# A change to a kernel

A Trainium2 kernel in raw Bass. Each change is traced through the code before it is run; then its result is given, and at the end why.

## The inputs

From the reference program:

~~~python
kernel_name = 'mk_dlrm_tower_d1_rec_r8_98f66c'
~~~

The reference program's inputs, by name, type and shape:

~~~text
r_dense_t: float32 [512, 256]
ids: int32 [512, 26]
tbl_0: float32 [1000, 64]
tbl_1: float32 [1250, 64]
tbl_2: float32 [1000, 64]
tbl_3: float32 [1250, 64]
tbl_4: float32 [125000, 64]
tbl_5: float32 [1250, 64]
tbl_6: float32 [1250, 64]
tbl_7: float32 [125000, 64]
tbl_8: float32 [125000, 64]
tbl_9: float32 [1250, 64]
tbl_10: float32 [1000, 64]
tbl_11: float32 [12500, 64]
tbl_12: float32 [1000, 64]
tbl_13: float32 [1250, 64]
tbl_14: float32 [1000, 64]
tbl_15: float32 [1250, 64]
tbl_16: float32 [1250, 64]
tbl_17: float32 [12500, 64]
tbl_18: float32 [1250, 64]
tbl_19: float32 [1250, 64]
tbl_20: float32 [1250, 64]
tbl_21: float32 [1000, 64]
tbl_22: float32 [1250, 64]
tbl_23: float32 [1000, 64]
tbl_24: float32 [1250, 64]
tbl_25: float32 [1000, 64]
W_top1: float32 [768, 512]
b_top1: float32 [512]
W_top2: float32 [512, 256]
b_top2: float32 [256]
W_top3: float32 [256, 1]
L0_rec_Wd: float32 [128, 256]
L0_rec_gd: float32 [128]
L0_rec_bd: float32 [128]
L0_rec_Ws: float32 [128, 64]
L0_rec_gs: float32 [128]
L0_rec_bs: float32 [128]
L0_rec_Wsi: float32 [32, 26]
L0_rec_gsi: float32 [32]
L0_rec_bsi: float32 [32]
L0_rec_Wl: float32 [512, 528]
L0_rec_gl: float32 [512]
L0_rec_bl: float32 [512]
~~~

## The kernel

This version passes the check below. Parts that the changes do not touch are left out, as marked.

~~~python
from contextlib import ExitStack
import numpy as np
import concourse.bass as bass
from concourse import mybir
B = 512
NF = 26
D = 64
E = 128
P = 32
MAXD, USED = 512, 384
DD = 256
H1, H2 = 512, 256
EPS = 1e-5
BT = 128
ROUNDS = B // BT
TILES = BT * NF // 128
STARTS = [0, 4, 8, 10, 14, 18, 20, 24, TILES]
GROUPS = len(STARTS) - 1
GT = 4
BANK_B = 16
BANKS = BT // BANK_B
PATTERN = 13
HALF = 64
BLK = 4
CHUNKS = 5
QUARTERS = 4
ZB = BT // QUARTERS
ZS = BANK_B // QUARTERS
Z_COPIES = ((0, 3), (3, 6), (6, BANKS))
Z_LAST = {stop - 1: n for n, (start, stop) in enumerate(Z_COPIES)}
SUMS = P + 2
TOPK = (USED + DD) // 128
MIX = 1
PAIR = 4
STEPS = ROUNDS * GROUPS
LAST = ROUNDS - 1
SQUARES = [(jb, ib) for jb in range(P // 8) for ib in range(jb, P // 8)]
Z_AT = [SQUARES.index((jb, jb)) - jb for jb in range(P // 8)]
Z_ORDER = 3, 2, "sums", 1, 0
Z_PARTS = len(Z_ORDER)
Z_READY = 5, 5, 4, 4, 3
TURN_Z = {GROUPS + 3: Z_ORDER[:3], GROUPS + 4: Z_ORDER[3:]}
TURN_PAIRS = GROUPS + 5
TURNS = (4,), (0, 1, 2, 3)
LATE_TURNS = (4,), (2, 3), (0, 1)
LAYER1, LAYER2 = GROUPS + 5, GROUPS + 6
LAYERS = (4, 2), (3, 0, 1)
FIRST, FINAL = LATE_TURNS[0][0], LATE_TURNS[-1][-1]
STATS = GROUPS + 6
TURN_L = GROUPS + 8
TOP1 = {GROUPS + 9: (0, 1), GROUPS + 10: (2, 3)}
RELU1 = GROUPS + 10
TOP2 = GROUPS + 11
EARLY_OUT = BT * (LAST - 1)
OUT_STEP = STEPS - 4
POOL_SCALES = STEPS - 4, STEPS - 3, STEPS - 2
WARM = ()
QUIET = ()
def group_tiles(q):
    return list(range(STARTS[q], STARTS[q + 1]))
def bank_parts(m):
    n = BANK_B // 2
    mm, base = m % (BANKS // 2), PATTERN * (m // (BANKS // 2))
    parts = []
    for tt in range(n * NF * mm // HALF, (n * NF * (mm + 1) - 1) // HALF + 1):
        first, last = HALF * tt // NF, (HALF * tt + HALF - 1) // NF
        lo, hi = max(first, n * mm), min(last, n * mm + n - 1)
        parts.append((base + tt, tt, P * (lo - n * mm), P * (hi + 1 - n * mm), lo - first, hi + 1 - first))
    return parts
def last_bank(q):
    return max(m for m in range(BANKS) if any(p[0] in group_tiles(q) for p in bank_parts(m)))
assert all(bank_parts(m)[-1][0] in group_tiles(m) for m in range(BANKS))
VEC = {}
# ... lines 74 to 77 left out
NVEC = sum(n for _, n in VEC.values())
def dlrm_tower(nc, tbl, ids, base, ident, vecs, bs_row, ws_t, wsi_rows, places, slots, dense_t, wd_t, wl_chunks, picks, w1, w2, out):
    fp32, i32 = mybir.dt.float32, mybir.dt.int32
    ALU, ACT, AX = mybir.AluOpType, mybir.ActivationFunctionType, mybir.AxisListType
    ctx = ExitStack()
    with ctx:
        def sb(name, shape, dt=fp32):
            return ctx.enter_context(nc.sbuf_tensor(name, shape, dt))
        def ps(name, shape):
            return ctx.enter_context(nc.psum_tensor(name, shape, fp32))
        def sem(name):
            return ctx.enter_context(nc.semaphore(name))
        idx = sb("idx", [128, ROUNDS * TILES], i32)
        idx_base = sb("idx_base", [128, ROUNDS * TILES], i32)
        identity = sb("identity", [128, 128])
# ... lines 93 to 102 left out
        dense = sb("dense", [128, DD // 128, B])
        wd = sb("wd", [128, DD // 128, E])
# ... lines 105 to 113 left out
        def col(name, k=0, n=1):
            at = VEC[name][0] + k
            return vec[:, at:at + n]
        xn = sb("xn", [128, ROUNDS, E])
        x_stats = sb("x_stats", [128, ROUNDS, 6])
        x_mean_var = sb("x_mean_var", [128, ROUNDS, 2])
        x_std = sb("x_std", [128, ROUNDS])
        x_rstd = sb("x_rstd", [128, ROUNDS])
        x_t = sb("x_t", [128, B])
        emb = sb("emb", [128, TILES, D])
        emb_t = sb("emb_t", [128, 2, GT // 2, 128])
        u_sq = sb("u_sq", [128, 2, GT, E])
        u_var = sb("u_var", [128, 2, GT])
        u_std = sb("u_std", [128, 2, GT])
        u_rstd = sb("u_rstd", [128, 2, GT])
        u_norm = sb("u_norm", [128, TILES, E])
        y = sb("y", [128, 2, BANK_B, P])
        y_sq = sb("y_sq", [128, 2, BANK_B, P])
        y_var = sb("y_var", [128, 2, BANK_B])
        y_std = sb("y_std", [128, 2, BANK_B])
        y_rstd = sb("y_rstd", [128, 2, BANK_B])
        x_sum = sb("x_sum", [128, ROUNDS, 2])
        rows = sb("rows", [128, BT, P + 2])
        z_raw = sb("z_raw", [128, ZB, P + 1])
        z = sb("z", [128, CHUNKS * 128])
        z_t = sb("z_t", [128, CHUNKS, BT])
        stats = sb("stats", [128, 6])
        mean_var = sb("mean_var", [128, 2])
        carrier = sb("carrier", [128, 1])
        l_std = sb("l_std", [128, 1])
# ... lines 144 to 148 left out
        h2 = sb("h2", [128, H2 // 128, B])
        y_out = sb("y_out", [1, B])
        ps_u = ps("ps_u", [128, 2, 2, GT, E])
        ps_y = ps("ps_y", [128, 2, 512])
        ps_z = ps("ps_z", [128, 512])
        ps_p = ps("ps_p", [128, 512])
        ids_in, base_in, ident_in, vec_in, bs_in = (sem(n) for n in ("ids_in", "base_in", "ident_in", "vec_in", "bs_in"))
        ws_in, wsi_in, dense_in, wd_in = (sem(n) for n in ("ws_in", "wsi_in", "dense_in", "wd_in"))
        wl_in, pick_in, w1_in, w2_in = (sem(n) for n in ("wl_in", "pick_in", "w1_in", "w2_in"))
# ... lines 158 to 165 left out
        x_mm, x_stat, x_aggr, x_root, x_inv, x_norm, x_tr, x_ready = (
            sem(n) for n in ("x_mm", "x_stat", "x_aggr", "x_root", "x_inv", "x_norm", "x_tr", "x_ready"))
        emb_turned, emb_copied = sem("emb_turned"), sem("emb_copied")
        u_mm, u_squared, u_root, u_inv, u_scaled = (
            sem(n) for n in ("u_mm", "u_squared", "u_root", "u_inv", "u_scaled"))
        y_mm, y_shifted, y_squared, y_summed, y_root, y_inv, y_scaled = (
            sem(n) for n in ("y_mm", "y_shifted", "y_squared", "y_summed", "y_root", "y_inv", "y_scaled"))
# ... lines 173 to 176 left out
        h1_mm, h1_ready, h2_mm, h2_ready, out_mm, out_copied, stored = (
            sem(n) for n in ("h1_mm", "h1_ready", "h2_mm", "h2_ready", "out_mm", "out_copied", "stored"))
        rows_scaled = sem("rows_scaled")
# ... lines 180 to 182 left out
        h2_part = [sem(f"h2_part{c}") for c in range(H2 // 128)]
        def wait(eng, s, n):
            if n > 0:
                eng.wait_ge(s, n)
        def live(g):
            return 0 <= g < STEPS
        def round_at(s, lag):
            r = (s - lag) // GROUPS
            return r if (s - lag) % GROUPS == 0 and 0 <= r < LAST else None
        def due(s, lag):
            return round_at(s, lag) is not None
        def due_of(s, table):
            return [(round_at(s, lag), what) for lag, what in table.items() if due(s, lag)]
        def z_copy_of(m):
            return next(n for n, (start, stop) in enumerate(Z_COPIES) if start <= m < stop)
        def z_cols(slot):
            at = (P + 1) * (slot - ZS * Z_COPIES[z_copy_of(slot // ZS)][0])
            return slice(at, at + P + 1)
        def z_rows(jb):
            whole = z[:, :]
            return bass.AP(whole.tensor, whole.offset + 64 * Z_AT[jb], [list(whole.ap[0]), [8, 8], [64, P // 8], [1, 8]])
        def z_of_sums():
            whole = z[:, :]
            at = 64 * SQUARES.index((2, 2)) + 32
            return bass.AP(whole.tensor, whole.offset + at, [list(whole.ap[0]), [128, 2], [8, 4], [1, 4]])
        U00, U01, U10, U11 = (ps_u[:, g, k, :, :].rearrange("p k e -> p (k e)") for g in range(2) for k in range(2))
        Y0, Y1 = ps_y[:, 0, :], ps_y[:, 1, :]
        H1_BANKS = U10[:, 0:BT], U11[:, 0:BT], Y0[:, 0:BT], U01[:, 0:BT]
        Z_TURN_BANKS = Y1, ps_z[:, :], Y1
        L_TURN_BANKS = Y1[:, 0:BT], ps_z[:, 0:BT], ps_p[:, 0:BT]
        H2_BANKS = ps_z[:, 0:BT], Y1[:, 0:BT]
        def spare_bank(g):
            return ps_u[:, g % 2, 1, :, :].rearrange("p k e -> p (k e)")
        LAYER_K, DENSE_K = tuple(range(USED // 128)), tuple(range(USED // 128, TOPK))
        block = ctx.enter_context(nc.Block())
        @block.sync
        def _(sp):
            sp.dma_start(idx[:, :], ids).then_inc(ids_in, 16)
            sp.dma_start(idx_base[:, :], base).then_inc(base_in, 16)
            sp.dma_start(ws_raw[:, :], ws_t).then_inc(ws_in, 16)
            sp.dma_start(wsi_raw[:, :, :], wsi_rows).then_inc(wsi_in, 16)
            sp.dma_start(place[:, :, :], places).then_inc(wsi_in, 16)
            sp.dma_start(identity[:, :], ident).then_inc(ident_in, 16)
            sp.dma_start(wd[:, :, :], wd_t).then_inc(wd_in, 16)
            sp.dma_start(dense[:, :, :], dense_t).then_inc(dense_in, 16)
            sp.dma_start(vec[:, :], vecs).then_inc(vec_in, 16)
            sp.dma_start(bs_rep[:, :], bs_row).then_inc(bs_in, 16)
            sp.wait_ge(gathered[0], 16 * len(group_tiles(0)))
            sp.dma_start(pick[:, :, :, :], picks).then_inc(pick_in, 16)
            sp.dma_start(slot[:, :, :], slots).then_inc(slot_in, 16)
            sp.wait_ge(gathered[2], 16 * len(group_tiles(2)))
            sp.dma_start(wl[:, :, :], wl_chunks).then_inc(wl_in, 16)
            sp.wait_ge(gathered[4], 16 * len(group_tiles(4)))
            sp.dma_start(w_top1[:, :, :], w1).then_inc(w1_in, 16)
            sp.wait_ge(gathered[6], 16 * len(group_tiles(6)))
            sp.dma_start(w_top2[:, :, :], w2).then_inc(w2_in, 16)
            sp.wait_ge(out_copied, 3)
            sp.dma_start(out, y_out[:, :]).then_inc(stored, 16)
            sp.wait_ge(stored, 16)
        @block.gpsimd
        def _(pool):
            pool.wait_ge(idx_ready, 1)
            for t in range(ROUNDS):
                for q in range(GROUPS):
                    wait(pool, emb_turned, GROUPS * (t - 1) + q + 1)
                    for k in group_tiles(q):
                        g = TILES * t + k
                        pool.indirect_dma_start(
                            emb[:, k, :], None, tbl, bass.IndirectOffsetOnAxis(ap=idx[:, g:g + 1], axis=0),
                        ).then_inc(gathered[q], 16)
            for g in POOL_SCALES:
                b0 = BANK_B * (g % BANKS)
                pool.wait_ge(y_inv, g + 1)
                pool.wait_ge(z_mm, g + 1 - BANKS)
                nc.gpsimd.tensor_tensor(rows[:, b0:b0 + BANK_B, 2:P + 2], y[:, g % 2, :, :],
                                        y_rstd[:, g % 2, :].unsqueeze(2).broadcast_to([128, BANK_B, P]),
                                        ALU.mult).then_inc(rows_scaled, 1)
        @block.tensor
        def _(pe):
            def project_dense(rounds):
                pe.wait_ge(dense_in, 16)
                pe.wait_ge(wd_in, 16)
                for r in rounds:
                    for k in range(DD // 128):
                        mm = nc.tensor.matmul(ps_p[:, E * r:E * (r + 1)], dense[:, k, BT * r:BT * (r + 1)], wd[:, k, :],
                                              start=(k == 0), stop=(k == DD // 128 - 1))
                if rounds[-1] == LAST:
                    mm.then_inc(x_mm, 1)
            def turn_dense():
                pe.wait_ge(x_norm, 1)
                for r in range(ROUNDS):
                    mm = nc.tensor.transpose(ps_p[:, BT * r:BT * (r + 1)], xn[:, r, :], identity[:, :])
                mm.then_inc(x_tr, 1)
            def bias_row():
                pe.wait_ge(bs_in, 16)
                pe.wait_ge(wsi_step, 3)
                nc.tensor.matmul(ps_z[:, 0:P], bs_rep[:, :], wsi[0:NF, 0, 0, :], start=True, stop=True).then_inc(shift_mm, 1)
            def sum_dense():
                pe.wait_ge(x_ready, 1)
                pe.wait_ge(filled, 2)
                for r in range(ROUNDS):
                    mm = nc.tensor.matmul(ps_p[:, r:r + 1], x_t[:, BT * r:BT * (r + 1)], rows[:, 0, 0:1],
                                          start=True, stop=True)
                mm.then_inc(sx_mm, 1)
            def weights_of_sums(chunks):
                if chunks[0] == 0:
                    pe.wait_ge(sx_ready, 1)
                    pe.wait_ge(wl_in, 16)
                    pe.wait_ge(mix_step, 3 * CHUNKS)
                for c in chunks:
                    nc.tensor.matmul(ps_p[0:SUMS, :], sum_mix[:, c, :], wl[:, c, :], start=(c == 0),
                                     stop=(c == CHUNKS - 1)).then_inc(sum_mm, 1)
            def place_sums(c):
                pe.wait_ge(wl_sum_ready, 1)
                pe.wait_ge(slot_in, 16)
                if c == CHUNKS - 1:
                    pe.wait_ge(wl_scaled, CHUNKS - 1)
                nc.tensor.matmul(ps_p[:, :], slot[:, c - (CHUNKS - 2), :], wl_sum[:, :], start=True,
                                 stop=True).then_inc(placed_mm, 1)
            def turn_gathers(g):
                r, q = divmod(g, GROUPS)
                pe.wait_ge(gathered[q], 16 * len(group_tiles(q)) * (r + 1))
                wait(pe, u_scaled, g - 1)
                wait(pe, emb_copied, g)
                for i, k in enumerate(group_tiles(q)[::2]):
                    mm = nc.tensor.transpose(ps_u[:, g % 2, 0, 2 + i, :],
                                             emb[:, k:k + 2, :].rearrange("p k d -> p (k d)"), identity[:, :])
                mm.then_inc(emb_turned, 1)
            def project(g):
                pe.wait_ge(emb_copied, g + 1)
                if due(g, TURN_PAIRS):
                    pe.wait_ge(zt_copied, len(TURNS) * round_at(g, TURN_PAIRS) + 1)
                for i in range(len(group_tiles(g % GROUPS)) // 2):
                    for half in range(2):
                        rows_of = slice(D * half, D * (half + 1))
                        mm = nc.tensor.matmul(ps_u[:, g % 2, half, i, :], emb_t[rows_of, g % 2, i, :], ws_c[rows_of, :],
                                              start=True, stop=True)
                mm.then_inc(u_mm, 1)
            def mix_features(g):
                pe.wait_ge(u_scaled, g + 1)
                wait(pe, y_shifted, g)
                parts = bank_parts(g % BANKS)
                for n, (tile, tt, lo, hi, b0, b1) in enumerate(parts):
                    for w in range(2):
                        rows_of = slice(HALF * w, HALF * (w + 1))
                        mm = nc.tensor.matmul(ps_y[:, w, lo:hi], u_norm[rows_of, tile, :], wsi[rows_of, tt, b0:b1, :],
                                              start=(n == 0), stop=(n == len(parts) - 1), skip_group_check=True)
                mm.then_inc(y_mm, 1)
            def pairs(g):
                r, m = divmod(g, BANKS)
                if g in POOL_SCALES:
                    pe.wait_ge(rows_scaled, g - POOL_SCALES[0] + 1)
                else:
                    pe.wait_ge(y_scaled, min(g, POOL_SCALES[0]) + 1)
                if m == 0:
                    pe.wait_ge(x_placed, r + 1)
                if m in (start for start, _ in Z_COPIES):
                    wait(pe, z_copied, len(Z_COPIES) * r + z_copy_of(m))
                for b in range(BANK_B * m, BANK_B * (m + 1)):
                    quarter, bb = b % QUARTERS, b // QUARTERS
# ... lines 343 to 345 left out
            def turn_pairs(r, chunks, bank):
                pe.wait_ge(z_ready, Z_PARTS * r + max(Z_READY[c] for c in chunks))
                for i, c in enumerate(chunks):
                    mm = nc.tensor.transpose(bank[:, BT * i:BT * (i + 1)], z[:, 128 * c:128 * (c + 1)], identity[:, :])
                mm.then_inc(z_turned, 1)
            def interaction_layer(r, chunks, bank):
                for c in chunks:
                    if c == FIRST:
                        pe.wait_ge(wl_scaled, CHUNKS)
                    mm = nc.tensor.matmul(bank, z_t[:, c, :], wl[:, c, :], start=(c == FIRST), stop=(c == FINAL))
                if chunks[-1] == FINAL:
                    mm.then_inc(l_mm, 1)
            def turn_layer(r, bank):
                pe.wait_ge(l_scaled, r + 1)
                for c in range(USED // 128):
                    mm = nc.tensor.transpose(bank[:, BT * c:BT * (c + 1)], l_norm[:, 128 * c:128 * (c + 1)], identity[:, :])
                mm.then_inc(l_turned, 1)
            def late_turn_layer():
                for c in range(USED // 128):
                    pe.wait_ge(l_scaled, LAST + c + 1)
                    nc.tensor.transpose(L_TURN_BANKS[c], l_norm[:, 128 * c:128 * (c + 1)], identity[:, :]).then_inc(l_turned, 1)
            def top1(r, chunks):
                if chunks[0] == 0:
# ... lines 369 to 378 left out
            def top2(r):
                pe.wait_ge(w2_in, 16)
                pe.wait_ge(h1_ready, r + 1)
                for c in range(H2 // 128):
                    for k in range(H1 // 128):
                        mm = nc.tensor.matmul(ps_p[:, BT * c:BT * (c + 1)], w_top2[:, k, 128 * c:128 * (c + 1)],
                                              h1[:, k, :], start=(k == 0), stop=(k == H1 // 128 - 1))
                mm.then_inc(h2_mm, 1)
            def last_but_one_top1_dense():
                pe.wait_ge(u_scaled, STEPS - 1)
                pe.wait_ge(w1_in, 16)
                for c in range(H1 // 128):
# ... lines 391 to 395 left out
            def last_but_one_top1(chunks):
                pe.wait_ge(lt_ready, LAST)
                for c in chunks:
                    for k in LAYER_K:
                        mm = nc.tensor.matmul(U00[:, BT * c:BT * (c + 1)], w_top1[:, k, 128 * c:128 * (c + 1)], l_t[:, k, :],
                                              start=False, stop=(k == LAYER_K[-1]), skip_group_check=True)
                if chunks[-1] == H1 // 128 - 1:
                    mm.then_inc(h1_mm, 1)
            def last_but_one_top2():
                pe.wait_ge(w2_in, 16)
                pe.wait_ge(h1_ready, LAST)
                for c in range(H2 // 128):
                    for k in range(H1 // 128):
                        mm = nc.tensor.matmul(U00[:, BT * c:BT * (c + 1)], w_top2[:, k, 128 * c:128 * (c + 1)],
                                              h1[:, k, :], start=(k == 0), stop=(k == H1 // 128 - 1))
                mm.then_inc(h2_mm, 1)
            def late_top1_dense(chunks):
                pe.wait_ge(u_scaled, STEPS)
                if 2 in chunks:
                    pe.wait_ge(y_shifted, STEPS)
# ... lines 416 to 419 left out
            def late_top1():
                for k in LAYER_K:
                    pe.wait_ge(lt_part[k], 1)
                    for c in range(H1 // 128):
                        mm = nc.tensor.matmul(H1_BANKS[c], w_top1[:, k, 128 * c:128 * (c + 1)], l_t[:, k, :], start=False,
                                              stop=(k == LAYER_K[-1]))
                        if k == LAYER_K[-1]:
                            mm.then_inc(late_h1_mm, 1)
            def late_top2():
                for k in range(H1 // 128):
                    pe.wait_ge(h1_part[k], 1)
                    for c in range(H2 // 128):
                        mm = nc.tensor.matmul(H2_BANKS[c], w_top2[:, k, 128 * c:128 * (c + 1)], h1_late[:, k, :],
                                              start=(k == 0), stop=(k == H1 // 128 - 1))
                        if k == H1 // 128 - 1:
                            mm.then_inc(late_h2_mm, 1)
            def output(row, b0, b1):
                for k in range(H2 // 128):
                    mm = nc.tensor.matmul(row, col("w3", k), h2[:, k, b0:b1], start=(k == 0), stop=(k == H2 // 128 - 1))
                mm.then_inc(out_mm, 1)
            def keep_warm(g):
                wait(pe, u_scaled, g - 1)
                nc.tensor.matmul(spare_bank(g), identity[:, :], dense[:, 0, :], start=True, stop=True)
            def stages_ahead_of_projection(s):
                if due(s, TURN_PAIRS):
                    r = round_at(s, TURN_PAIRS)
                    if r > 0:
                        pe.wait_ge(h2_ready, r)
                    else:
                        pe.wait_ge(wl_scaled, CHUNKS)
                    if s == OUT_STEP + 1:
                        pe.wait_ge(out_copied, 1)
                    turn_pairs(r, TURNS[0], spare_bank(s))
                    turn_pairs(r, TURNS[1], ps_p[:, :])
                if due(s, LAYER2):
                    interaction_layer(round_at(s, LAYER2), LAYERS[1], ps_p[:, :])
                if due(s, TURN_L):
                    turn_layer(round_at(s, TURN_L), ps_p[:, :])
                for r, chunks in due_of(s, TOP1):
                    top1(r, chunks)
                if due(s, TOP2):
                    top2(round_at(s, TOP2))
            def stages_behind_mixing(s):
                if due(s, LAYER1):
                    r = round_at(s, LAYER1)
                    pe.wait_ge(zt_copied, len(TURNS) * (r + 1))
                    interaction_layer(r, LAYERS[0], ps_p[:, :])
                if s == 0:
                    project_dense((2, 3))
                    bias_row()
                if s == 1:
                    turn_dense()
                if s == 2:
                    sum_dense()
                if s == 4:
                    weights_of_sums((0, 1))
                if s == 5:
                    weights_of_sums((2, 3))
                if s == 6:
                    weights_of_sums((4,))
                if s == 7:
                    place_sums(3)
                if s == 9:
                    place_sums(4)
                if s == OUT_STEP:
                    pe.wait_ge(h2_ready, LAST - 1)
                    pe.wait_ge(u_scaled, s)
                    output(spare_bank(s + 1)[0:1, EARLY_OUT:2 * EARLY_OUT], 0, EARLY_OUT)
                if s in WARM or s >= GROUPS and s % GROUPS in QUIET:
                    keep_warm(s + 1)
            def step(s):
                turn_gathers(s)
                if live(s - PAIR):
                    pairs(s - PAIR)
                stages_ahead_of_projection(s)
                project(s)
                if live(s - MIX):
                    mix_features(s - MIX)
                stages_behind_mixing(s)
            pe.wait_ge(ident_in, 16)
            pe.wait_ge(ws_step, 3)
            project_dense((0, 1))
            for s in range(STEPS - 2):
                step(s)
            turn_gathers(STEPS - 2)
            pairs(STEPS - 6)
            project(STEPS - 2)
            mix_features(STEPS - 3)
            turn_gathers(STEPS - 1)
            pairs(STEPS - 5)
            project(STEPS - 1)
# ... lines 511 to 536 left out
            last_but_one_top2()
            late_top2()
            pe.wait_ge(h2_ready, LAST)
            output(U00[0:1, BT * (LAST - 1):BT * LAST], EARLY_OUT, BT * LAST)
            for c in range(H2 // 128):
                pe.wait_ge(h2_part[c], 1)
            output(ps_p[0:1, BT * LAST:], BT * LAST, B)
        @block.scalar
        def _(act):
            act.wait_ge(filled, 1)
            nc.scalar.activation(l_std[:, :], eps[:, :], ACT.Sqrt)
            def root_dense():
                act.wait_ge(x_aggr, ROUNDS)
                nc.scalar.activation(x_std[:, :], x_mean_var[:, :, 1], ACT.Sqrt, bias=eps[:, :]).then_inc(x_root, 1)
            def scale_dense():
                act.wait_ge(vec_in, 16)
                act.wait_ge(x_tr, 1)
                nc.scalar.activation(x_t[:, :], ps_p[:, :], ACT.Identity, bias=col("bd"), scale=col("gd")).then_inc(x_ready, 1)
            def copy_bias_row():
                act.wait_ge(shift_mm, 1)
                nc.scalar.copy(shift[:, :, :], ps_z[:, 0:P].unsqueeze(1).broadcast_to([128, BANK_B // 2, P])).then_inc(shift_ready, 1)
            def copy_dense_sums():
                act.wait_ge(sx_mm, 1)
                nc.scalar.copy(x_sum[:, :, 0], ps_p[:, 0:ROUNDS]).then_inc(sx_ready, 1)
            def copy_weights_of_sums():
                act.wait_ge(sum_mm, CHUNKS)
                nc.scalar.copy(wl_sum[:, :], ps_p[0:SUMS, :]).then_inc(wl_sum_ready, 1)
            def copy_gathers(g):
                n = len(group_tiles(g % GROUPS)) // 2
                act.wait_ge(emb_turned, g + 1)
                wait(act, u_mm, g - 1)
                nc.scalar.copy(emb_t[:, g % 2, 0:n, :], ps_u[:, g % 2, 0, 2:2 + n, :]).then_inc(emb_copied, 1)
            def square_u(g):
                act.wait_ge(u_mm, g + 1)
                for k in range(len(group_tiles(g % GROUPS))):
                    a = nc.scalar.activation(u_sq[:, g % 2, k, :], ps_u[:, g % 2, k % 2, k // 2, :], ACT.Square,
                                             accum_out=u_var[:, g % 2, k:k + 1])
                a.then_inc(u_squared, 1)
            def root_u(g):
                n = len(group_tiles(g % GROUPS))
                act.wait_ge(u_squared, g + 1)
                wait(act, u_inv, g - 1)
                nc.scalar.activation(u_std[:, g % 2, 0:n], u_var[:, g % 2, 0:n], ACT.Sqrt, bias=eps[:, :],
                                     scale=1.0 / E).then_inc(u_root, 1)
            def square_y(g):
                act.wait_ge(y_shifted, g + 1)
                wait(act, y_summed, g - 1)
                nc.scalar.activation(y_sq[:, g % 2, :, :], y[:, g % 2, :, :], ACT.Square).then_inc(y_squared, 1)
            def root_y(g):
                act.wait_ge(y_summed, g + 1)
                wait(act, y_inv, g - 1)
                nc.scalar.activation(y_std[:, g % 2, :], y_var[:, g % 2, :], ACT.Sqrt, bias=eps[:, :],
                                     scale=1.0 / P).then_inc(y_root, 1)
            def place_x(r):
                act.wait_ge(x_ready, 1)
                wait(act, z_mm, BANKS * r)
                nc.scalar.copy(rows[:, :, 1].rearrange("e (s q) -> e s q", q=QUARTERS),
                               x_t[:, BT * r:BT * (r + 1)].rearrange("e (q s) -> e s q", q=QUARTERS)).then_inc(x_placed, 1)
            def copy_z(g):
# ... lines 596 to 598 left out
                if n == 0:
                    wait(act, z_ready, Z_PARTS * r)
                slots = slice(ZS * Z_COPIES[n][0], ZS * Z_COPIES[n][1])
                width = (slots.stop - slots.start) * (P + 1)
                nc.scalar.copy(z_raw[:, slots, :], ps_z[:, 0:width].rearrange("p (b j) -> p b j", j=P + 1)).then_inc(z_copied, 1)
            def copy_pairs(r, n, chunks, bank):
                act.wait_ge(z_turned, len(TURNS) * r + n + 1)
                wait(act, l_mm, r)
                width = BT * len(chunks)
                nc.scalar.copy(z_t[:, chunks[0]:chunks[-1] + 1, :],
                               bank[:, 0:width].rearrange("p (k b) -> p k b", b=BT)).then_inc(zt_copied, 1)
            def root_l(r):
                act.wait_ge(l_aggr, r + 1)
                nc.scalar.activation(l_std[:, :], mean_var[:, 1:2], ACT.Sqrt, bias=eps[:, :]).then_inc(l_root, 1)
            def scale_l(r, bank):
                act.wait_ge(l_turned, r + 1)
                wait(act, h1_mm, r)
                for c in range(USED // 128):
                    a = nc.scalar.activation(l_t[:, c, :], bank[:, BT * c:BT * (c + 1)], ACT.Identity, bias=col("bl", c),
                                             scale=col("gl", c))
                a.then_inc(lt_ready, 1)
            def relu1(r, bank=ps_p):
                act.wait_ge(h1_mm, r + 1)
                wait(act, h2_mm, r)
                for c in range(H1 // 128):
                    a = nc.scalar.activation(h1[:, c, :], bank[:, BT * c:BT * (c + 1)], ACT.Relu, bias=col("b1", c))
                a.then_inc(h1_ready, 1)
            def relu2(r, bank=ps_p):
                act.wait_ge(h2_mm, r + 1)
                for c in range(H2 // 128):
                    a = nc.scalar.activation(h2[:, c, BT * r:BT * (r + 1)], bank[:, BT * c:BT * (c + 1)],
                                             ACT.Relu, bias=col("b2", c))
                a.then_inc(h2_ready, 1)
            def late_scale_l(c):
                act.wait_ge(l_turned, LAST + c + 1)
                nc.scalar.activation(l_t[:, c, :], L_TURN_BANKS[c], ACT.Identity, bias=col("bl", c),
                                     scale=col("gl", c)).then_inc(lt_part[c], 1)
            def late_relu1(c):
                act.wait_ge(late_h1_mm, c + 1)
                nc.scalar.activation(h1_late[:, c, :], H1_BANKS[c], ACT.Relu, bias=col("b1", c)).then_inc(h1_part[c], 1)
            def late_relu2(c):
                act.wait_ge(late_h2_mm, c + 1)
                nc.scalar.activation(h2[:, c, BT * LAST:], H2_BANKS[c], ACT.Relu, bias=col("b2", c)).then_inc(h2_part[c], 1)
            def step(s):
                copy_gathers(s)
                if s == OUT_STEP + 1:
                    act.wait_ge(out_mm, 1)
                    nc.scalar.copy(y_out[:, 0:EARLY_OUT], spare_bank(s)[0:1, EARLY_OUT:2 * EARLY_OUT]).then_inc(out_copied, 1)
                if due(s, TURN_PAIRS):
                    r = round_at(s, TURN_PAIRS)
                    copy_pairs(r, 0, TURNS[0], spare_bank(s))
                    copy_pairs(r, 1, TURNS[1], ps_p[:, :])
                if live(s - MIX - 1):
                    square_y(s - MIX - 1)
                if live(s - PAIR) and (s - PAIR) % BANKS in Z_LAST:
                    copy_z(s - PAIR)
                if s % GROUPS == PAIR - 1:
                    place_x(s // GROUPS)
                if due(s, TURN_L):
                    scale_l(round_at(s, TURN_L), ps_p[:, :])
                if due(s, RELU1):
                    relu1(round_at(s, RELU1))
                square_u(s)
                root_u(s)
                if live(s - MIX - 1):
                    root_y(s - MIX - 1)
                if due(s, STATS):
                    root_l(round_at(s, STATS))
                if due(s, TOP2):
                    relu2(round_at(s, TOP2))
                if s == 0:
                    root_dense()
                    copy_bias_row()
                if s == 1:
                    scale_dense()
                if s == 2:
                    copy_dense_sums()
                if s == 6:
                    copy_weights_of_sums()
# ... lines 678 to 699 left out
                copy_pairs(LAST, n, chunks, Z_TURN_BANKS[n])
            root_l(LAST)
            late_scale_l(0)
            late_scale_l(2)
            relu1(LAST - 1, U00)
            late_relu1(0)
            late_relu1(2)
            relu2(LAST - 1, U00)
            late_relu2(0)
            act.wait_ge(out_mm, 3)
            nc.scalar.copy(y_out[:, BT * LAST:], ps_p[0:1, BT * LAST:]).then_inc(out_copied, 1)
        @block.vector
        def _(dve):
            nc.vector.memset(eps[:, :], EPS).then_inc(filled, 1)
            nc.vector.memset(rows[:, :, 0], 1.0).then_inc(filled, 1)
            nc.vector.memset(x_sum[:, :, 1], 1.0).then_inc(filled, 1)
            dve.wait_ge(ids_in, 16)
            dve.wait_ge(base_in, 16)
            nc.vector.tensor_tensor(idx[:, :], idx[:, :], idx_base[:, :], ALU.add).then_inc(idx_ready, 1)
            dve.wait_ge(ws_in, 16)
            nc.vector.tensor_reduce(ws_mean[:, :], ws_raw[:, :], AX.X, ALU.add).then_inc(ws_step, 1)
# ... lines 721 to 724 left out
            def place_wsi():
                dve.wait_ge(wsi_in, 32)
                nc.vector.tensor_reduce(wsi_mean[:, :], wsi_raw[:, :, :], AX.X, ALU.add).then_inc(wsi_step, 1)
                dve.wait_ge(wsi_step, 1)
                nc.vector.scalar_tensor_tensor(wsi_raw[:, :, :], wsi_mean[:, :].unsqueeze(2).broadcast_to([128, PATTERN, P]),
                                               -1.0 / P, wsi_raw[:, :, :], ALU.mult, ALU.add).then_inc(wsi_step, 1)
                dve.wait_ge(wsi_step, 2)
# ... lines 732 to 735 left out
            def norm_dense():
                dve.wait_ge(x_mm, 1)
                for r in range(ROUNDS):
                    nc.vector.bn_stats(x_stats[:, r, :], ps_p[:, E * r:E * (r + 1)]).then_inc(x_stat, 1)
                for r in range(ROUNDS):
                    dve.wait_ge(x_stat, r + 1)
                    nc.vector.bn_aggr(x_mean_var[:, r, :], x_stats[:, r, :]).then_inc(x_aggr, 1)
            def scale_dense():
                dve.wait_ge(x_root, 1)
                nc.vector.reciprocal(x_rstd[:, :], x_std[:, :]).then_inc(x_inv, 1)
                dve.wait_ge(x_inv, 1)
                for r in range(ROUNDS):
# ... lines 748 to 765 left out
            def scale_wl(chunks):
                for c in chunks:
                    dve.wait_ge(sum_mm, c + 1)
                    nc.vector.tensor_scalar(wl[:, c, :], wl[:, c, :], gb[:, 3, c:c + 1], None, ALU.mult).then_inc(wl_scaled, 1)
            def scale_wl_beside_sums(c):
                dve.wait_ge(sum_mm, c + 1)
                dve.wait_ge(placed_mm, c - (CHUNKS - 2) + 1)
                nc.vector.scalar_tensor_tensor(wl[:, c, :], wl[:, c, :], gb[:, 3, c:c + 1], ps_p[:, :], ALU.mult,
                                               ALU.add).then_inc(wl_scaled, 1)
            def invert_u(g):
                n = len(group_tiles(g % GROUPS))
                dve.wait_ge(u_root, g + 1)
                nc.vector.reciprocal(u_rstd[:, g % 2, 0:n], u_std[:, g % 2, 0:n]).then_inc(u_inv, 1)
            def scale_u(g):
                r, q = divmod(g, GROUPS)
                n, k = len(group_tiles(q)), STARTS[q]
                dve.wait_ge(u_inv, g + 1)
                wait(dve, y_mm, BANKS * (r - 1) + last_bank(q) + 1)
                rstd = u_rstd[:, g % 2, 0:n].rearrange("p (i h) -> p h i", h=2)
                nc.vector.tensor_tensor(u_norm[:, k:k + n, :].rearrange("p (i h) e -> p h i e", h=2),
                                        ps_u[:, g % 2, :, 0:n // 2, :],
                                        rstd.unsqueeze(3).broadcast_to([128, 2, n // 2, E]), ALU.mult).then_inc(u_scaled, 1)
            def shift_y(g):
                dve.wait_ge(y_mm, g + 1)
                if g - 2 in POOL_SCALES:
                    dve.wait_ge(rows_scaled, g - 1 - POOL_SCALES[0])
                else:
                    wait(dve, y_scaled, g - 1)
                nc.vector.scalar_tensor_tensor(y[:, g % 2, :, :].rearrange("e (w b) p -> e w (b p)", w=2), ps_y[:, :, 0:BANK_B // 2 * P], col("gs"),
                                               shift[:, :, :].rearrange("e b p -> e (b p)").unsqueeze(1).broadcast_to([128, 2, BANK_B // 2 * P]),
                                               ALU.mult, ALU.add).then_inc(y_shifted, 1)
            def sum_y(g):
                dve.wait_ge(y_squared, g + 1)
                wait(dve, y_root, g - 1)
                nc.vector.tensor_reduce(y_var[:, g % 2, :], y_sq[:, g % 2, :, :], AX.X, ALU.add).then_inc(y_summed, 1)
            def invert_y(g):
                dve.wait_ge(y_root, g + 1)
                if g - 2 in POOL_SCALES:
                    dve.wait_ge(rows_scaled, g - 1 - POOL_SCALES[0])
                nc.vector.reciprocal(y_rstd[:, g % 2, :], y_std[:, g % 2, :]).then_inc(y_inv, 1)
            def scale_y(g):
                b0 = BANK_B * (g % BANKS)
                dve.wait_ge(y_inv, g + 1)
                wait(dve, z_mm, g + 1 - BANKS)
                nc.vector.tensor_tensor(rows[:, b0:b0 + BANK_B, 2:P + 2],
                                        y[:, g % 2, :, :], y_rstd[:, g % 2, :].unsqueeze(2).broadcast_to([128, BANK_B, P]),
                                        ALU.mult).then_inc(y_scaled, 1)
            def turn_z(r, part):
                if part == Z_ORDER[0]:
                    dve.wait_ge(z_copied, len(Z_COPIES) * (r + 1))
                    wait(dve, z_turned, len(TURNS) * r)
                elif part == "sums":
                    dve.wait_ge(z_ready, Z_PARTS * r + 2)
                    dve.wait_ge(sx_ready, 1)
                else:
                    dve.wait_ge(z_ready, Z_PARTS * r + Z_ORDER.index(part) - (1 if part == 1 else 0))
                if part == "sums":
                    nc.vector.transpose(z_of_sums(), z_raw[:, :, 0])
                    at = 64 * SQUARES.index((2, 2)) + 24
                    nc.vector.tensor_copy(z[:, at:at + 2], x_sum[:, r, :]).then_inc(z_ready, 1)
                else:
                    nc.vector.transpose(z_rows(part), z_raw[:, :, 1 + 8 * part:9 + 8 * part].rearrange(
                        "p b j -> p j b")).then_inc(z_ready, 1)
            def stats_l(r, bank):
                dve.wait_ge(l_mm, r + 1)
                nc.vector.bn_stats(stats[:, :], bank).then_inc(l_stat, 1)
                dve.wait_ge(l_stat, r + 1)
                nc.vector.memset(carrier[:, :], 0.0)
                nc.vector.bn_aggr(mean_var[:, :], stats[:, :]).then_inc(l_aggr, 1)
            def scale_l(r, bank):
                dve.wait_ge(l_root, r + 1)
                nc.vector.reciprocal(l_rstd[:, :], l_std[:, :]).then_inc(l_inv, 1)
                dve.wait_ge(l_inv, r + 1)
                nc.vector.tensor_scalar(l_norm[:, :], bank[:, 0:USED], mean_var[:, 0:1], l_rstd[:, :], ALU.subtract,
                                        ALU.mult).then_inc(l_scaled, 1)
            def late_scale_l(bank):
                dve.wait_ge(l_root, LAST + 1)
                nc.vector.reciprocal(l_rstd[:, :], l_std[:, :]).then_inc(l_inv, 1)
                dve.wait_ge(l_inv, LAST + 1)
                for c in range(USED // 128):
                    nc.vector.tensor_scalar(l_norm[:, 128 * c:128 * (c + 1)], bank[:, 128 * c:128 * (c + 1)], mean_var[:, 0:1],
                                            l_rstd[:, :], ALU.subtract, ALU.mult).then_inc(l_scaled, 1)
            def late_place_l(c):
                dve.wait_ge(l_turned, LAST + c + 1)
                nc.vector.tensor_scalar(l_t[:, c, :], L_TURN_BANKS[c], col("gl", c), col("bl", c), ALU.mult,
                                        ALU.add).then_inc(lt_part[c], 1)
            def late_relu1(c):
                dve.wait_ge(late_h1_mm, c + 1)
                nc.vector.tensor_scalar(h1_late[:, c, :], H1_BANKS[c], col("b1", c), 0.0, ALU.add, ALU.max).then_inc(h1_part[c], 1)
            def late_relu2(c):
                dve.wait_ge(late_h2_mm, c + 1)
                nc.vector.tensor_scalar(h2[:, c, BT * LAST:], H2_BANKS[c], col("b2", c), 0.0, ALU.add,
                                        ALU.max).then_inc(h2_part[c], 1)
            def step(s):
                if live(s - MIX - 1):
                    shift_y(s - MIX - 1)
                if live(s - 1):
                    invert_u(s - 1)
                    scale_u(s - 1)
                if live(s - MIX - 2):
                    invert_y(s - MIX - 2)
                    scale_y(s - MIX - 2)
                if live(s - MIX - 1):
                    sum_y(s - MIX - 1)
                if due(s, STATS):
                    stats_l(round_at(s, STATS), ps_p[:, :])
                for r, parts in due_of(s, TURN_Z):
                    for part in parts:
                        turn_z(r, part)
                if due(s, STATS + 1):
                    scale_l(round_at(s, STATS + 1), ps_p[:, :])
                if s == 0:
                    norm_dense()
                    scale_dense()
                    dve.wait_ge(vec_in, 16)
                    dve.wait_ge(shift_ready, 1)
                if s == 1:
                    mix_gsi_bsi()
                if s == 5:
                    scale_wl((0, 1))
                if s == 6:
                    scale_wl((2,))
                if s == 7:
                    scale_wl_beside_sums(3)
                if s == 9:
                    scale_wl_beside_sums(4)
# ... lines 892 to 916 left out
            scale_l(LAST - 1, ps_p[:, :])
            for part in Z_ORDER:
                turn_z(LAST, part)
            stats_l(LAST, ps_p[:, :])
            late_scale_l(ps_p[:, :])
            late_place_l(1)
            late_relu1(1)
            late_relu1(3)
            late_relu2(1)
            dve.wait_ge(out_mm, 2)
            nc.vector.tensor_copy(y_out[:, EARLY_OUT:BT * LAST], U00[0:1, BT * (LAST - 1):BT * LAST]).then_inc(out_copied, 1)
def stream_rows():
    at = HALF * np.arange(TILES)[:, None] + np.arange(128)[None, :] % HALF
    t, n = at // NF, at % NF
    half = np.broadcast_to(np.arange(128)[None, :] // HALF, at.shape)
    sample = BANK_B * (t // (BANK_B // 2)) + BANK_B // 2 * half + t % (BANK_B // 2)
    return sample, n
def rows_of_wsi(wsi):
    _, n = stream_rows()
    return np.ascontiguousarray(wsi.T[n[:PATTERN]].transpose(1, 0, 2))
def sample_places():
    out = np.zeros((128, PATTERN, BLK), np.float32)
    for tt in range(PATTERN):
        for r in range(128):
            out[r, tt, (HALF * tt + r % HALF) // NF - HALF * tt // NF] = 1
    return out
def sum_slots():
    out = np.zeros((SUMS, 2, 128), np.float32)
    for n in range(SUMS):
        c, j, i = (n // 16, 4 + n % 16 // 4, n % 4) if n < P else (0, 3, n - P)
        assert j > i
        out[n, c, 64 + 8 * j + i] = 1
    return out
# ... lines 950 to 958 left out
def kernel(**inputs):
# ... lines 960 to 964 left out
    def by_row(x):
        x = x.reshape(ROUNDS, QUARTERS, ZB, NF).transpose(0, 2, 1, 3).reshape(ROUNDS, BT, NF)
        sample, n = stream_rows()
        return np.ascontiguousarray(x[:, sample, n].reshape(ROUNDS * TILES, 128).T)
    def columns(x, n):
        return x.reshape(n, 128).T
    def k_major(x):
        return np.ascontiguousarray(x.reshape(-1, 128, x.shape[1]).transpose(1, 0, 2))
# ... lines 973 to 992 left out
    arrays = {
        "tbl": np.concatenate(tables, axis=0),
        "ids": by_row(a["ids"]),
        "base": by_row(np.tile(starts, (B, 1))),
        "ident": np.eye(128, dtype=np.float32),
        "vecs": np.concatenate([small[n] for n in VEC], axis=1),
        "bs_row": np.tile(a["L0_rec_bs"][None, :], (NF, 1)),
# ... lines 1000 to 1012 left out
    for name, x in arrays.items():
        arrays[name] = np.ascontiguousarray(x)
        args.append(nc.dram_tensor(name, x.shape, mybir.dt.from_np(x.dtype), kind="ExternalInput").ap())
    args.append(nc.dram_tensor("out", (1, B), mybir.dt.float32, kind="ExternalOutput").ap())
# ... lines 1017 to 1020 left out
~~~

## The check

Each version is built for the chip and then run in the instruction-level simulator with its race detector on. The run must end, and the outputs must be finite and agree with the reference within bounds. A version can fail by a data race, a semaphore race, a deadlock, NaN or inf, wrong values, a read of memory that it has not written, or a refusal by the build. The simulator fills memory that was never written with NaN and refuses most reads of bytes that still belong to an earlier tile.

## Change 1, to the kernel above

~~~diff
--- before.py
+++ after.py
@@ -54,8 +54,6 @@
 EARLY_OUT = BT * (LAST - 1)
 OUT_STEP = STEPS - 4
 POOL_SCALES = STEPS - 4, STEPS - 3, STEPS - 2
-WARM = ()
-QUIET = ()
 def group_tiles(q):
     return list(range(STARTS[q], STARTS[q + 1]))
 def bank_parts(m):
@@ -131,7 +129,7 @@
         y_sq = sb("y_sq", [128, 2, BANK_B, P])
         y_var = sb("y_var", [128, 2, BANK_B])
         y_std = sb("y_std", [128, 2, BANK_B])
-        y_rstd = sb("y_rstd", [128, 2, BANK_B])
+        y_rstd_late = sb("y_rstd_late", [128, 2, BANK_B])
         x_sum = sb("x_sum", [128, ROUNDS, 2])
         rows = sb("rows", [128, BT, P + 2])
         z_raw = sb("z_raw", [128, ZB, P + 1])
@@ -211,6 +209,10 @@
         Z_TURN_BANKS = Y1, ps_z[:, :], Y1
         L_TURN_BANKS = Y1[:, 0:BT], ps_z[:, 0:BT], ps_p[:, 0:BT]
         H2_BANKS = ps_z[:, 0:BT], Y1[:, 0:BT]
+        def y_rstd(g):
+            if g >= POOL_SCALES[0]:
+                return y_rstd_late[:, g % 2, :]
+            return ps_u[:, g % 2, 1, 3, E - BANK_B:E]
         def spare_bank(g):
             return ps_u[:, g % 2, 1, :, :].rearrange("p k e -> p (k e)")
         LAYER_K, DENSE_K = tuple(range(USED // 128)), tuple(range(USED // 128, TOPK))
@@ -218,13 +220,10 @@
         @block.sync
         def _(sp):
             sp.dma_start(idx[:, :], ids).then_inc(ids_in, 16)
-            sp.dma_start(idx_base[:, :], base).then_inc(base_in, 16)
             sp.dma_start(ws_raw[:, :], ws_t).then_inc(ws_in, 16)
+            sp.dma_start(identity[:, :], ident).then_inc(ident_in, 16)
             sp.dma_start(wsi_raw[:, :, :], wsi_rows).then_inc(wsi_in, 16)
             sp.dma_start(place[:, :, :], places).then_inc(wsi_in, 16)
-            sp.dma_start(identity[:, :], ident).then_inc(ident_in, 16)
-            sp.dma_start(wd[:, :, :], wd_t).then_inc(wd_in, 16)
-            sp.dma_start(dense[:, :, :], dense_t).then_inc(dense_in, 16)
             sp.dma_start(vec[:, :], vecs).then_inc(vec_in, 16)
             sp.dma_start(bs_rep[:, :], bs_row).then_inc(bs_in, 16)
             sp.wait_ge(gathered[0], 16 * len(group_tiles(0)))
@@ -255,19 +254,18 @@
                 pool.wait_ge(y_inv, g + 1)
                 pool.wait_ge(z_mm, g + 1 - BANKS)
                 nc.gpsimd.tensor_tensor(rows[:, b0:b0 + BANK_B, 2:P + 2], y[:, g % 2, :, :],
-                                        y_rstd[:, g % 2, :].unsqueeze(2).broadcast_to([128, BANK_B, P]),
+                                        y_rstd(g).unsqueeze(2).broadcast_to([128, BANK_B, P]),
                                         ALU.mult).then_inc(rows_scaled, 1)
         @block.tensor
         def _(pe):
-            def project_dense(rounds):
+            def project_dense():
                 pe.wait_ge(dense_in, 16)
                 pe.wait_ge(wd_in, 16)
-                for r in rounds:
+                for r in range(ROUNDS):
                     for k in range(DD // 128):
                         mm = nc.tensor.matmul(ps_p[:, E * r:E * (r + 1)], dense[:, k, BT * r:BT * (r + 1)], wd[:, k, :],
                                               start=(k == 0), stop=(k == DD // 128 - 1))
-                if rounds[-1] == LAST:
-                    mm.then_inc(x_mm, 1)
+                mm.then_inc(x_mm, 1)
             def turn_dense():
                 pe.wait_ge(x_norm, 1)
                 for r in range(ROUNDS):
@@ -303,10 +301,14 @@
                 r, q = divmod(g, GROUPS)
                 pe.wait_ge(gathered[q], 16 * len(group_tiles(q)) * (r + 1))
                 wait(pe, u_scaled, g - 1)
+                wait(pe, y_scaled, min(g - MIX - 2, POOL_SCALES[0]))
                 wait(pe, emb_copied, g)
                 for i, k in enumerate(group_tiles(q)[::2]):
-                    mm = nc.tensor.transpose(ps_u[:, g % 2, 0, 2 + i, :],
-                                             emb[:, k:k + 2, :].rearrange("p k d -> p (k d)"), identity[:, :])
+                    for half in range(2):
+                        rows_of = slice(HALF * half, HALF * (half + 1))
+                        mm = nc.tensor.transpose(ps_u[:, g % 2, half, 2, HALF * i:HALF * (i + 1)],
+                                                 emb[rows_of, k:k + 2, :].rearrange("p k d -> p (k d)"),
+                                                 identity[rows_of, rows_of])
                 mm.then_inc(emb_turned, 1)
             def project(g):
                 pe.wait_ge(emb_copied, g + 1)
@@ -437,9 +439,6 @@
                 for k in range(H2 // 128):
                     mm = nc.tensor.matmul(row, col("w3", k), h2[:, k, b0:b1], start=(k == 0), stop=(k == H2 // 128 - 1))
                 mm.then_inc(out_mm, 1)
-            def keep_warm(g):
-                wait(pe, u_scaled, g - 1)
-                nc.tensor.matmul(spare_bank(g), identity[:, :], dense[:, 0, :], start=True, stop=True)
             def stages_ahead_of_projection(s):
                 if due(s, TURN_PAIRS):
                     r = round_at(s, TURN_PAIRS)
@@ -449,6 +448,7 @@
                         pe.wait_ge(wl_scaled, CHUNKS)
                     if s == OUT_STEP + 1:
                         pe.wait_ge(out_copied, 1)
+                    pe.wait_ge(emb_copied, s + 1)
                     turn_pairs(r, TURNS[0], spare_bank(s))
                     turn_pairs(r, TURNS[1], ps_p[:, :])
                 if due(s, LAYER2):
@@ -464,9 +464,6 @@
                     r = round_at(s, LAYER1)
                     pe.wait_ge(zt_copied, len(TURNS) * (r + 1))
                     interaction_layer(r, LAYERS[0], ps_p[:, :])
-                if s == 0:
-                    project_dense((2, 3))
-                    bias_row()
                 if s == 1:
                     turn_dense()
                 if s == 2:
@@ -484,9 +481,9 @@
                 if s == OUT_STEP:
                     pe.wait_ge(h2_ready, LAST - 1)
                     pe.wait_ge(u_scaled, s)
-                    output(spare_bank(s + 1)[0:1, EARLY_OUT:2 * EARLY_OUT], 0, EARLY_OUT)
-                if s in WARM or s >= GROUPS and s % GROUPS in QUIET:
-                    keep_warm(s + 1)
+                    pe.wait_ge(y_scaled, s - MIX - 1)
+                    output(ps_u[0:1, (s + 1) % 2, 0, 3, :], 0, BT)
+                    output(ps_u[0:1, (s + 1) % 2, 1, 3, :], BT, EARLY_OUT)
             def step(s):
                 turn_gathers(s)
                 if live(s - PAIR):
@@ -496,9 +493,10 @@
                 if live(s - MIX):
                     mix_features(s - MIX)
                 stages_behind_mixing(s)
+            project_dense()
+            bias_row()
             pe.wait_ge(ident_in, 16)
             pe.wait_ge(ws_step, 3)
-            project_dense((0, 1))
             for s in range(STEPS - 2):
                 step(s)
             turn_gathers(STEPS - 2)
@@ -543,6 +541,9 @@
             output(ps_p[0:1, BT * LAST:], BT * LAST, B)
         @block.scalar
         def _(act):
+            act.dma_start(idx_base[:, :], base).then_inc(base_in, 16)
+            act.dma_start(wd[:, :, :], wd_t).then_inc(wd_in, 16)
+            act.dma_start(dense[:, :, :], dense_t).then_inc(dense_in, 16)
             act.wait_ge(filled, 1)
             nc.scalar.activation(l_std[:, :], eps[:, :], ACT.Sqrt)
             def root_dense():
@@ -565,7 +566,8 @@
                 n = len(group_tiles(g % GROUPS)) // 2
                 act.wait_ge(emb_turned, g + 1)
                 wait(act, u_mm, g - 1)
-                nc.scalar.copy(emb_t[:, g % 2, 0:n, :], ps_u[:, g % 2, 0, 2:2 + n, :]).then_inc(emb_copied, 1)
+                nc.scalar.copy(emb_t[:, g % 2, 0:n, :].rearrange("p i (h r) -> p h i r", h=2),
+                               ps_u[:, g % 2, :, 2, 0:HALF * n].rearrange("p h (i r) -> p h i r", r=HALF)).then_inc(emb_copied, 1)
             def square_u(g):
                 act.wait_ge(u_mm, g + 1)
                 for k in range(len(group_tiles(g % GROUPS))):
@@ -642,8 +644,9 @@
             def step(s):
                 copy_gathers(s)
                 if s == OUT_STEP + 1:
-                    act.wait_ge(out_mm, 1)
-                    nc.scalar.copy(y_out[:, 0:EARLY_OUT], spare_bank(s)[0:1, EARLY_OUT:2 * EARLY_OUT]).then_inc(out_copied, 1)
+                    act.wait_ge(out_mm, 2)
+                    nc.scalar.copy(y_out[:, 0:EARLY_OUT].rearrange("o (h b) -> o h b", h=2),
+                                   ps_u[0:1, s % 2, :, 3, :]).then_inc(out_copied, 1)
                 if due(s, TURN_PAIRS):
                     r = round_at(s, TURN_PAIRS)
                     copy_pairs(r, 0, TURNS[0], spare_bank(s))
@@ -706,7 +709,7 @@
             late_relu1(2)
             relu2(LAST - 1, U00)
             late_relu2(0)
-            act.wait_ge(out_mm, 3)
+            act.wait_ge(out_mm, 4)
             nc.scalar.copy(y_out[:, BT * LAST:], ps_p[0:1, BT * LAST:]).then_inc(out_copied, 1)
         @block.vector
         def _(dve):
@@ -802,13 +805,13 @@
                 dve.wait_ge(y_root, g + 1)
                 if g - 2 in POOL_SCALES:
                     dve.wait_ge(rows_scaled, g - 1 - POOL_SCALES[0])
-                nc.vector.reciprocal(y_rstd[:, g % 2, :], y_std[:, g % 2, :]).then_inc(y_inv, 1)
+                nc.vector.reciprocal(y_rstd(g), y_std[:, g % 2, :]).then_inc(y_inv, 1)
             def scale_y(g):
                 b0 = BANK_B * (g % BANKS)
                 dve.wait_ge(y_inv, g + 1)
                 wait(dve, z_mm, g + 1 - BANKS)
                 nc.vector.tensor_tensor(rows[:, b0:b0 + BANK_B, 2:P + 2],
-                                        y[:, g % 2, :, :], y_rstd[:, g % 2, :].unsqueeze(2).broadcast_to([128, BANK_B, P]),
+                                        y[:, g % 2, :, :], y_rstd(g).unsqueeze(2).broadcast_to([128, BANK_B, P]),
                                         ALU.mult).then_inc(y_scaled, 1)
             def turn_z(r, part):
                 if part == Z_ORDER[0]:
@@ -923,7 +926,7 @@
             late_relu1(1)
             late_relu1(3)
             late_relu2(1)
-            dve.wait_ge(out_mm, 2)
+            dve.wait_ge(out_mm, 3)
             nc.vector.tensor_copy(y_out[:, EARLY_OUT:BT * LAST], U00[0:1, BT * (LAST - 1):BT * LAST]).then_inc(out_copied, 1)
 def stream_rows():
     at = HALF * np.arange(TILES)[:, None] + np.arange(128)[None, :] % HALF
~~~

### Trace

1. Hunks in order.
- `WARM`, `QUIET` and `keep_warm` go.
- SBUF `y_rstd` becomes `y_rstd_late`. A function `y_rstd(g)` gives `ps_u[:, g % 2, 1, 3, 112:128]` for g < 28 and SBUF for g >= 28.
- The loads of `idx_base`, `wd` and `dense` move to the scalar queue, and `identity` moves forward.
- The Pool multiply takes `y_rstd(g)`.
- `project_dense` covers all four rounds. It and `bias_row` run ahead of step 0.
- `turn_gathers` waits on `y_scaled` and makes 64-row transposes into slot 2 of both halves; `copy_gathers` follows that layout.
- `turn_pairs` gets an `emb_copied` wait.
- The early output splits over slot 3 of two banks. The `out_mm` thresholds become 2, 3 and 4.
- `invert_y` and `scale_y` use the function.

2. Removed names. Are `WARM`, `QUIET` or `keep_warm` still read? The only reader was the deleted `if s in WARM`. `keep_warm` only wrote a spare bank and signalled nothing. Closed.

3. Loads. `base_in`, `wd_in` and `dense_in` still get 16 each from one DMA, and the readers wait for 16. `wsi_in` gets 32 from two DMAs and its reader waits 32. No load on the scalar queue has a wait in front of it, and `bs_rep` is issued before sync waits for `gathered[0]`. No count changes.

4. Start of TensorE. `project_dense` fills four 128-column parts of `ps_p`, then `x_mm` rises. `identity` is not read until after `ident_in`. `bias_row` now blocks on `wsi_step` 3 before `turn_gathers(0)`. Can VectorE get there? `norm_dense` needs only `x_mm`, which comes earlier on TensorE. `scale_dense` needs `x_root`, which ScalarE issues in step 0 behind `copy_gathers(0)`, so behind `bias_row`. A cycle exists only if `place_wsi()` is called behind the `x_root` wait. Its call is in left-out lines; the printed `if s == 0` list has no such call, and it must precede that list's `shift_ready` wait. The printed lines show no cycle.

5. Transposes. For half 1, input is `emb[64:128, k:k+2, :]`, 64 partitions by 128, and identity is the 64x64 block at partitions 64 to 127. Output is [128, 64] at slot 2, columns 64i. Groups have 2 or 4 tiles, so i is at most 1 and columns end at 128. Do the two row tiles meet in one bank? `ps_u[:, g % 2, half, ...]` is 2 KiB per half, so each row tile has its own bank, and `project` uses the same assignment. The Trainium skill's PSUM page makes different row tiles in one bank the danger; that is avoided here.

6. The copy. Destination `p h i r` takes `emb_t[:, g % 2, i, 64h + r]`; source is half h, column 64i + r. Shapes are [128, 2, n, 64] on both sides. Row 64h + r of pair i lands at its own column, so the later projection sees the former layout.

7. Copy against later writers. ScalarE now reads the half-1 bank, which `turn_pairs` writes at slot 0 in steps 13, 21 and 29. The line `pe.wait_ge(emb_copied, s + 1)` separates them. `project` already waits for the same value.

8. `y_rstd` in PSUM, middle trip. In VectorE step t, `scale_u(t - 1)` comes first, then `invert_y(t - 3)` writes bank (t - 1) % 2, half 1. For t = 15 that is g = 12, parity 0. ScalarE's `square_u(14)` is finished, since `scale_u(14)` waited through `u_inv`, `u_root` and `u_squared`. TensorE next touches parity 0 in `turn_gathers(16)`, which waits `y_scaled` 13, meaning `scale_y(12)` done. TensorE step 15 uses parity 1 only. ScalarE's `copy_gathers(16)` waits for those transposes.

9. Ends of that wait. g = 3 gives 0, no wait, and no statistic exists in parity 1 yet. g = 4 gives 1, `scale_y(0)`. g = 30 gives 27. g = 31 gives min(28, 28) = 28, which is `scale_y(27)`, the last PSUM one. Is it reachable? `scale_y(g - 4)` needs `mix_features(g - 4)`, issued in TensorE step g - 3, and `scale_u(g - 2)`, whose `project(g - 2)` is from step g - 2. Both precede `turn_gathers(g)`, so no cycle forms.

10. Overwrites of the statistic. `invert_y(g)` follows `shift_y(g)`, whose `y_scaled` g - 1 covers `scale_y(g - 2)`. For g = 30 and 31 the `rows_scaled` waits 1 and 2 protect `y_rstd_late` from Pool's reads of g = 28 and 29.

11. Legality. GpSimd may not touch PSUM; it runs only for `POOL_SCALES` 28, 29, 30, where `y_rstd` returns SBUF. `scale_y` has one PSUM tensor input, `y` being SBUF, so the two-PSUM-input warning of the Trainium skill's PSUM page does not apply. `reciprocal` writes fp32.

12. Early output, step 28. Both rows are [1, 128] in parity 1, slot 3. The wait `u_scaled` 28 covers `scale_u(27)`; `y_scaled` 26 covers `scale_y(25)`, the last parity-1 statistic there. In step 29 the transposes write slot 2 of the same banks. Does their bank-wide flag clearing spoil slot 3? The PSUM page says bits are cleared, not data, and both output groups are already stopped. ScalarE copies after `emb_turned` 30 and `out_mm` 2; TensorE then waits `out_copied` 1 before `turn_pairs`.

13. Next writer of slot 3 is `invert_y(27)` in VectorE step 30, behind `scale_u(29)`. That needs `project(29)`, issued after the `out_copied` wait, so ScalarE's read comes first.

14. Counts. `output` is called four times: 1 and 2 early, 3 for `U00`, 4 for the last round. VectorE waits 3 and ScalarE waits 4. `out_copied` still reaches 3 with one copy for both early rows, viewed as [1, 2, 128] on both sides.

15. Tail. The late layers reuse `U01` and `U11`. Their wait `u_scaled` 32 follows VectorE step 30 where `scale_y(27)` was issued, and `turn_gathers(31)` has already waited for its completion. Parts of `late_top1_dense` are left out; the printed wait suffices for these banks.

16. Forecast. The riskiest new access is the statistic in a `ps_u` bank beside TensorE's writes; `wait(pe, y_scaled, min(g - MIX - 2, POOL_SCALES[0]))`, with the early output's own `y_scaled` wait, closes it. The residual doubt is the earlier `bias_row` wait, whose partner call is not printed. A pass is expected.

Verdict before the run: it passes the check (chance of passing: 85 in 100).

### Result

The version passed the check.

## Why change 1 passed

A near version failed with a data race:

~~~text
PsumBankConflict: PSUM bank conflict (core 0): PE WRITE(ps_u) and the earlier DVE WRITE(ps_u) both use PSUM bank 3, partitions 0-31, and nothing orders them: the earlier instruction is DVE instruction #269 and engine PE is only synchronized with DVE instructions through #264.
Prior Instruction I-3217 : DVE Reciprocal wait:S[rows_scaled]>=2 out=[dt.float32@ps_u_set+2032:[[2048, 128], [1, 16]]] in=[dt.float32@y_std_set+16:[[32, 128], [1, 16]]]  update:S[y_inv]++1
[cut]
~~~

From that version to this one:

~~~diff
--- before.py
+++ after.py
@@ -211,5 +211,5 @@
         H2_BANKS = ps_z[:, 0:BT], Y1[:, 0:BT]
         def y_rstd(g):
-            if g in POOL_SCALES:
+            if g >= POOL_SCALES[0]:
                 return y_rstd_late[:, g % 2, :]
             return ps_u[:, g % 2, 1, 3, E - BANK_B:E]
~~~

The weakest place is the end of the pipeline. `y_rstd(g)` puts the statistic in a `ps_u` bank that TensorE writes. Up to g = 27, `wait(pe, y_scaled, min(g - MIX - 2, POOL_SCALES[0]))` in `turn_gathers` holds TensorE back: its last call, g = 31, waits for 28, so `scale_y(27)` is done. No later `turn_gathers` exists to guard a statistic of g = 31.

`if g >= POOL_SCALES[0]:` sends 28 to 31 to SBUF. `POOL_SCALES` holds only 28, 29 and 30, so the near version's `if g in POOL_SCALES:` sent g = 31 to PSUM. The message fits: the Reciprocal waits for `rows_scaled` 2, which is g - 1 - 28 for g = 31, and its offset 2032 = 1024 + 512 + 384 + 112 is parity 1, half 1, slot 3, column 112: bank 3, `U11`.

The PE writer is not named; likely it is the late first layer, which takes `U11` through `H1_BANKS`. Its printed waits, `u_scaled` and `y_shifted` at `STEPS`, count work that VectorE issues before `invert_y(31)`.

The deciding rule is that two engines' accesses to one bank and quadrant must be ordered. It stands in the message and on the Trainium skill's PSUM page.

On a chip. No chip run of this version is shown, and a pass in the simulator leaves that open.

The trace in hindsight. The forecast was right. Steps 8 and 9 decided it: with 27 as "the last PSUM one", the waits of `turn_gathers`, with the early output's own `y_scaled` wait of step 12, cover every statistic kept in PSUM. Step 10 treats 31 as SBUF, and step 15 draws on that for the late reuse of `U11`; neither says that 31 lies outside `POOL_SCALES`, the one case the near version broke. 

Step 4 rested on the unprinted call of `place_wsi`, and step 15 on the partly left-out `late_top1_dense` and VectorE tail. The pass settles, for the simulator, the doubt about the early `bias_row` wait: no deadlock occurred.

To carry over. When a value moves into a PSUM bank that another engine reuses, check every index at the end of the loop against the waits that guard the bank, including the index that falls outside a special-case tuple.
